# A change to a kernel

A Trainium2 kernel in Tile. Each change is traced through the code before it is run; then its result is given, and at the end why.

## The inputs

From the reference program:

~~~python
kernel_name = 'mk_seq_preln_d2_jaxref_r4_53f6dd'
~~~

The reference program's inputs, by name, type and shape:

~~~text
L0_attn_x: float32 [4, 1024, 256]
L0_attn_ln_w: float32 [256]
L0_attn_ln_b: float32 [256]
L0_attn_Wi: float32 [64, 256]
L0_attn_bi: float32 [64]
L0_attn_Wf: float32 [64, 256]
L0_attn_bf: float32 [64]
L0_attn_Wz: float32 [64, 256]
L0_attn_bz: float32 [64]
L0_attn_Wo: float32 [64, 256]
L0_attn_bo: float32 [64]
L0_attn_Wp: float32 [256, 64]
L0_attn_bp: float32 [256]
L0_ffn_w12: float32 [8, 1024, 256]
L0_ffn_w3: float32 [8, 256, 512]
L0_ffn_gate_w: float32 [8, 256]
L1_attn_Q: float32 [64, 256, 16]
L1_attn_K: float32 [64, 256, 16]
L1_attn_V: float32 [64, 256, 16]
L1_attn_W: float32 [256, 64, 16]
L1_ffn_gate_w: bfloat16 [32, 256]
L1_ffn_bias: float32 [32]
L1_ffn_W1: bfloat16 [32, 256, 128]
L1_ffn_W3: bfloat16 [32, 256, 128]
L1_ffn_W2: bfloat16 [32, 128, 256]
L1_ffn_sw1: bfloat16 [128, 256]
L1_ffn_sw3: bfloat16 [128, 256]
L1_ffn_sw2: bfloat16 [256, 128]
~~~

## The kernel

This version passes the check below. Parts that the changes do not touch are left out, as marked.

~~~python
from contextlib import ExitStack
import concourse.bass as bass
import concourse.tile as tile
from concourse import mybir
from concourse._compat import with_exitstack
from concourse.masks import make_identity
F32 = mybir.dt.float32
BF16 = mybir.dt.bfloat16
I32 = mybir.dt.int32
AF = mybir.ActivationFunctionType
ALU = mybir.AluOpType
AX = mybir.AxisListType
PSUM = bass.MemoryType.PSUM
DRAM = bass.MemoryType.DRAM
P = 128
B, S, D = 4, 1024, 256
NC_ = D // P
NT = S // P
TT = B * NT
EPS = 1e-5
N0 = 64
E0, H0, K0 = 8, 512, 2
QROWS = B * S + P
NQ_A = -(-(B * S - E0 * (P - 1)) // P)
NQ_1 = (B * S + E0 * (P - 1)) // P
NQT = (B * S * K0 + E0 * (P - 1)) // P
NH, DH = 16, 64
# ... lines 28 to 35 stand in the diff
def block_kernel(
    ctx: ExitStack,
    tc: tile.TileContext,
    x_in,
    ln_wb,
    w_gates,
# ... lines 42 to 56 left out
    s_w1,
    s_w3,
    s_w2,
    out,
):
    nc = tc.nc
    const = ctx.enter_context(tc.tile_pool(name="const", bufs=1))
    xres = ctx.enter_context(tc.tile_pool(name="xres", bufs=1))
# ... lines 65 to 74 stand in the diff
            for b in (2 * pr, 2 * pr + 1):
                half = slice(hf * NT // 2, (hf + 1) * NT // 2)
                nc.sync.dma_start(out=x[b][:, half, :D], in_=x_view[b][:, half, :])
    ident = const.tile([P, P], F32, name="ident")
# ... lines 79 to 84 stand in the diff
        nc.vector.reciprocal(r, r)
        return r
    def ln_stats(pool, b, name):
        mv = pool.tile([P, NT, 2], F32, name=f"mv_{name}", tag="ln_mv")
        for i in range(NT):
            st = pool.tile([P, 6], F32, name=f"st_{name}_{i}", tag="ln_st")
            nc.vector.bn_stats(st, x[b][:, i, :D])
            nc.vector.bn_aggr(mv[:, i, :], st)
        return mv, rstd(pool, mv[:, :, 1], name)
    def normalized_T(pool, ps_pool, ps_tag, b, mv, r, name, evacuate, keep=None, bufs=None):
        for g in range(NT // 4):
            pts = [
                ps_pool.tile([P, 512], F32, name=f"pt_{name}_{g}_{c}", tag=ps_tag)
                for c in range(NC_)
            ]
            for q in range(4):
                i = 4 * g + q
                xn = pool.tile([P, D], F32, name=f"xn_{name}_{i}", tag="ln_xn", bufs=bufs)
                nc.vector.tensor_scalar(
                    xn, x[b][:, i, :D], mv[:, i, 0:1], r[:, i : i + 1], ALU.subtract, ALU.mult
                )
                if keep is not None:
                    keep(i, xn)
                for c in range(NC_):
                    nc.tensor.transpose(
                        pts[c][:, q * P : (q + 1) * P], xn[:, c * P : (c + 1) * P], ident
                    )
# ... lines 112 to 126 stand in the diff
        mid = ph.enter_context(tc.tile_pool(name="l2_mid", bufs=2))
        sm = ph.enter_context(tc.tile_pool(name="l2_small", bufs=2))
        ps_t = ph.enter_context(tc.tile_pool(name="l2_pst", bufs=2, space=PSUM))
        ps_h = ph.enter_context(tc.tile_pool(name="l2_psh", bufs=1, space=PSUM))
        ps_y = ph.enter_context(tc.tile_pool(name="l2_psy", bufs=1, space=PSUM))
        mixer = ExitStack()
        ps_g = mixer.enter_context(tc.tile_pool(name="l1_psg", bufs=2, space=PSUM))
        big = mixer.enter_context(tc.tile_pool(name="l1_big", bufs=1))
        NU = NT
        HT0 = NT // 2
        HS = S // 2
# ... lines 138 to 147 left out
        nc.scalar.dma_start(out=bp_t, in_=b_p.partition_broadcast(P))
        gate0_t = wff.tile([P, NC_, E0], F32, name="gate0_t")
        nc.scalar.dma_start(out=gate0_t, in_=gate0)
        w12_t = wff.tile([P, E0, NC_, 2 * H0], F32, name="w12_t")
        w3_t = wff.tile([P, E0, H0 // P, D], F32, name="w3_t")
        for e in range(E0):
            nc.sync.dma_start(out=w12_t[:, e], in_=w12[e])
# ... lines 155 to 168 stand in the diff
        def iota_f(name, n, step, base, channel):
            ti = rt.tile([P, n], I32, name=f"{name}_i", tag=f"iota_{n}")
            nc.gpsimd.iota(ti, pattern=[[step, n]], base=base, channel_multiplier=channel)
            tf = rt.tile([P, n], F32, name=name)
            nc.gpsimd.tensor_copy(tf, ti)
            return tf
        base1 = iota_f("base1", E0, QROWS, 1, 0)
        whole = iota_f("whole", B * S // P, P, 0, 0)
        tile_no = iota_f("tile_no", NQT, 1, 0, 0)
        expert_no = iota_f("expert_no", E0, 1, 0, 0)
        lane = iota_f("lane", E0, 0, -1, 1)
        runs = {}
        slots = rt.tile([P, TT, E0], F32, name="slots0")
        chosen = rt.tile([P, K0, TT], F32, name="chosen")
        prob = keep0.tile([P, K0, TT], F32, name="prob0")
# ... lines 184 to 195 stand in the diff
                in_=src, in_offset=None,
            ).ins
            for before in sent[-LAG + 1 :]:
                tc.declare_no_dep(i, before, reason="different rows")
            if len(sent) >= LAG:
                wait_for(i, sent[-LAG].name, "lag")
            sent.append(i)
        def stats(u, name):
            pr, hf = units0[u]
# ... lines 205 to 211 stand in the diff
            for par in range(2):
                r = sm.tile([P, HT0], F32, name=f"r_{name}_{par}", tag="r", bufs=4)
                nc.scalar.activation(r, var[par], AF.Sqrt, bias=eps_t)
                nc.vector.reciprocal(out[par], r)
        def transposed(u, name, evacuate):
            tiles = tiles_of(u)
            for par in range(2):
                xns = []
# ... lines 220 to 226 stand in the diff
                for c in range(NC_):
                    pt = ps_t.tile([P, HS], F32, name=f"pt_{name}_{par}_{c}", tag="t")
                    for q in range(HT0):
                        nc.tensor.transpose(
                            pt[:, q * P : (q + 1) * P], xns[q][:, c * P : (c + 1) * P], ident
                        )
                    evacuate(c, par, pt)
        carry = {}
        def tiles_of(u):
            pr, hf = units0[u]
            return [(2 * pr + par, hf * HT0 + q) for par in range(2) for q in range(HT0)]
        def l1_unit(u):
            pr, hf = units0[u]
            nm = f"l1_{u}"
            var = stats(u, nm)
            r1 = [sm.tile([P, HT0], F32, name=f"r1_{u}_{par}", tag=f"r1_{par}") for par in range(2)]
# ... lines 243 to 250 left out
            xT = xtp.tile([P, 2, NC_, HS], F32, name=f"l1_xT{u}", tag="xT")
# ... lines 252 to 320 left out
        def l2_route(u):
# ... lines 322 to 325 left out
            xT = xtp.tile([P, 2, NC_, HS], F32, name=f"l2_xT{u}", tag="xT")
# ... lines 327 to 338 left out
            top = sm.tile([P, NU, 8], F32, name=f"top_{u}", tag="top")
            rep = sm.tile([P, NU, 2 * E0], F32, name=f"rep_{u}", tag="rep")
# ... lines 341 to 347 left out
            t0 = u * NU
            ts = slice(t0, t0 + NU)
            run = sm.tile([P, NU + 1, E0], F32, name=f"run_{u}", tag="run")
# ... lines 351 to 357 left out
            pp = ps_t.tile([P, NU, E0], F32, name=f"pos_{u}", tag="t")
            nc.tensor.matmul(pp, lower, msk, start=True, stop=False)
            nc.tensor.matmul(pp, ones, run[:, :NU, :], start=False, stop=True)
            slot = slots[:, ts, :]
            nc.vector.tensor_add(slot, pp, base1.unsqueeze(1).to_broadcast([P, NU, E0]))
            nc.vector.tensor_mul(slot, slot, msk)
            srt = sm.tile([P, NU, 8], F32, name=f"srt_{u}", tag="srt")
            for n in range(NU):
                nc.vector.max(srt[:, n, :], slot[:, n, :])
            for k in range(K0):
                nc.vector.tensor_scalar(row[:, k, ts], srt[:, :, k], 1.0, None, ALU.subtract)
# ... lines 369 to 375 stand in the diff
            nc.vector.tensor_mul(pr, pr, msk)
            den = sm.tile([P, NU], F32, name=f"den_{u}", tag="den")
            nc.vector.tensor_reduce(den, pr, AX.X, ALU.add)
            nc.vector.reciprocal(den, den)
            nc.vector.tensor_mul(pr, pr, den.unsqueeze(2).to_broadcast([P, NU, E0]))
            for k in range(K0):
                pk = sm.tile([P, NU, E0], F32, name=f"pk_{u}_{k}", tag="pk")
                nc.vector.tensor_tensor(
                    pk, slot, srt[:, :, k : k + 1].to_broadcast([P, NU, E0]), ALU.is_equal
                )
                nc.vector.tensor_mul(pk, pk, pr)
                nc.vector.tensor_reduce(prob[:, k, ts], pk, AX.X, ALU.add)
        def l2_lengths(u, name):
            pn = ps_t.tile([P, E0], F32, name=f"pn_{name}", tag="t")
            nc.tensor.matmul(pn, ones, runs[u][:, NU, :], start=True, stop=True)
            return pn
# ... lines 392 to 398 stand in the diff
            )
            cnt = rt.tile([P, E0], F32, name=f"cnt_{name}")
            nc.vector.tensor_reduce(cnt, more, AX.X, ALU.add)
            return cnt
        def l2_cum(cnt, name):
            n = cnt.shape[-1]
            cum = rt.tile([P, n], F32, name=f"cum_{name}")
            nc.vector.tensor_tensor_scan(cum, ones[:, :n], cnt, 0.0, ALU.mult, ALU.add)
            return cum
        def l2_shift(cum, cnt, start, base, name):
            sh = rt.tile([P, E0], F32, name=f"shift_{name}")
# ... lines 410 to 483 left out
        def l2_load(t, src, n):
            xg = mid.tile([P, D + 2], F32, name=f"xg0_{t}", tag="xg", bufs=5)
# ... lines 486 to 492 left out
            for before in sent[n - LAG : n]:
                wait_for(i, before.name, "rows of the queue")
# ... lines 495 to 502 left out
            xgT = mid.tile([P, NC_, P], F32, name=f"xgT0_{t}", tag="xgT", bufs=3)
            nc.vector.tensor_copy(xgT, pt)
            return xgT
        pace = [None]
# ... lines 507 to 511 left out
            ph1 = ps_h.tile([P, H0], F32, name=f"ph1_{t}", tag="h1")
# ... lines 513 to 520 left out
            hid = mid.tile([P, H0], F32, name=f"hid0_{t}", tag="hid")
# ... lines 522 to 537 left out
            ys = mid.tile([P, D], F32, name=f"ys0_{t}", tag="ys", bufs=4)
# ... lines 539 to 543 left out
        def l2_experts(tiles, behind):
            n = len(tiles)
            xgs = {j: l2_load(j, *tiles[j][1:]) for j in range(AHEAD0)}
            xgTs, hids, hidTs = {}, {}, {}
# ... lines 548 to 550 left out
            for t in range(n + 2):
# ... lines 552 to 555 left out
                if 1 <= t <= n:
                    hidTs[t - 1] = l2_hidden_T(t - 1, hids[t - 1][0])
                if t == T_LATE:
                    mixer.close()
                    late.append(ph.enter_context(tc.tile_pool(name="l2_psl", bufs=2, space=PSUM)))
                bank = ps_y.tile([P, 2, D], F32, name=f"pxy_{t}", tag="y")
                if t >= 2:
                    py = bank[:, 1]
                    if t >= T_LATE:
                        py = late[0].tile([P, D], F32, name=f"py_{t}", tag="py")
                    l2_out(t - 2, hidTs.pop(t - 2), hids.pop(t - 2)[1], py)
# ... lines 567 to 577 stand in the diff
                        ap=back_i[:, k, col + n : col + n + 1], axis=0
                    ),
                ).ins
                if k == 0:
                    wait_for(gather, behind_inst.name, "two gathers a step")
                ygs.append(yg)
            def add():
                for k in range(K0):
                    nc.vector.scalar_tensor_tensor(
                        x[b][:, i, :D], ygs[k], prob[:, k, u * NU + n : u * NU + n + 1],
                        x[b][:, i, :D], ALU.mult, ALU.add,
                    )
            return add
# ... lines 591 to 611 left out
        back1 = l2_back(slice(0, 2 * NU), 2 * NU, [shA, shB1], [done], "1")
# ... lines 613 to 621 left out
        zero = sm.tile([P, D + 2], F32, name="zero1", tag="xn", bufs=4)
# ... lines 623 to 627 left out
        cumB = l2_cum(seg, "B")
        shB2 = l2_shift(cumB[:, E0:], seg[:, E0:], cnt1, NQ_A, "B2")
        half = (NQT - NQ_A) // 2
        listed.append(l2_tiles(cumB, [shB1, shB2], NQ_A, 0, half, "B"))
        listed.append(l2_tiles(cumB, [shB1, shB2], NQ_A, half, NQT - NQ_A - half, "C"))
        back2 = l2_back(slice(2 * NU, 4 * NU), 2 * NU, [shA, shB1, shB2], [done, cnt1], "2")
        first = in_sequence(0)
        adds = {}
        def behind(t):
# ... lines 637 to 647 stand in the diff
            for j in range(exp_i.shape[-1])
        ]
# ... lines 650 to 658 stand in the diff
        mid = ph.enter_context(tc.tile_pool(name="l3_mid", bufs=2))
        ps_s = ph.enter_context(tc.tile_pool(name="l3_pss", bufs=4, space=PSUM))
        ps_t = ph.enter_context(tc.tile_pool(name="l3_pst", bufs=2, space=PSUM))
        ps_a = ph.enter_context(tc.tile_pool(name="l3_psa", bufs=2, space=PSUM))
        NP = NH // 2
        HT = NT // 2
        ident_b = wat.tile([P, P], BF16, name="ident_b")
        nc.vector.tensor_copy(ident_b, ident)
        mask = wat.tile([P, HT * P], F32, name="mask_a")
        nc.gpsimd.memset(mask, 0.0)
        nc.gpsimd.affine_select(
            out=mask[:, 3 * P :], in_=mask[:, 3 * P :], compare_op=ALU.is_ge, fill=-MASKED, base=0,
            pattern=[[-1, P]], channel_multiplier=1,
# ... lines 672 to 674 left out
        nc.gpsimd.iota(sel_i, pattern=[[6, NT], [1, 2], [2, 3]], base=0, channel_multiplier=-1)
# ... lines 676 to 684 left out
        for cols in (slice(0, P), slice(P, NH * DH)):
# ... lines 686 to 733 left out
                    m = sm.tile([P, 2], F32, name=f"nm_{nm}_{i}_{par}", tag="nm", bufs=8)
# ... lines 735 to 819 left out
        paced = []
        GROUPS = [(0, 1), (2, 3), (4,), (5,), (6,), (7,)]
        units = [(b, p, g) for b in range(B) for p in range(NP) for g in range(len(GROUPS))]
        qs, ks, vs, ls, ys, pas, pes, pTs = {}, {}, {}, {}, {}, {}, {}, {}
        def project(b, p, what):
            if what == 0:
                qs[b, p] = l3_project(b, p, xTs[b], "q", wq_t, -1.0 / 256.0)
            elif what == 1:
                ks[b, p] = l3_project(b, p, xTs[b], "k", wk_t, 1.0)
            else:
                vs[b, p] = l3_project_v(b, p, xTs[b])
        for what in range(3):
            project(0, 0, what)
        n = len(units)
# ... lines 834 to 849 stand in the diff
            if 1 <= u <= n:
                b, p, g = units[u - 1]
                pTs[u - 1] = l3_transpose(f"{b}_{p}_{g}", GROUPS[g], pes.pop(u - 1))
            if u >= 2:
                b, p, g = units[u - 2]
                tiles = GROUPS[g]
                hf = tiles[0] // HT
                if tiles[0] % HT == 0:
                    pas[hf] = ps_a.tile([P, 512], F32, name=f"pa_{b}_{p}_{hf}", tag="a")
# ... lines 859 to 1106 stand in the diff
    def chunks(w):
        return w.reshape(NC_, P, -1).transpose(1, 0, 2)
    a = "L0_attn_"
    arrays = {
        "x_in": g[a + "x"],
        "ln_wb": np.stack([g[a + "ln_w"], g[a + "ln_b"]], -1).reshape(NC_, P, 2).transpose(1, 0, 2),
# ... lines 1113 to 1147 left out
~~~

## The check

Each version is built for the chip and then run in the instruction-level simulator with its race detector on. The run must end, and the outputs must be finite and agree with the reference within bounds. A version can fail by a data race, a semaphore race, a deadlock, NaN or inf, wrong values, a read of memory that it has not written, or a refusal by the build. The simulator fills memory that was never written with NaN and refuses most reads of bytes that still belong to an earlier tile. Tile gives a tile its slot at its first write; tiles of one tag take their slots in the order in which the code first writes them, while other ready work may be reordered; a deadlock over slots is found when the kernel is built.

## Change 1, to the kernel above

~~~diff
--- before.py
+++ after.py
@@ -28,8 +28,8 @@
 E1, I1, K1 = 32, 128, 4
 CAP = 2 * (2 * 512) * K1 // E1
 NSLOT = E1 * CAP
-NJ = NSLOT // P
-NTAB = 8
+XP = D + 2 + K1 + 1
+FAR = 1 << 20
 LOWEST = -3.0e38
 MASKED = -1.0e30
 @with_exitstack
@@ -65,10 +65,9 @@
     dram = ctx.enter_context(tc.tile_pool(name="dram", bufs=1, space=DRAM))
     x_view = x_in.rearrange("b (i p) d -> b p i d", p=P)
     out_view = out.rearrange("b (i p) d -> b p i d", p=P)
-    x = [xres.tile([P, NT, D + 2], F32, name=f"x{b}", tag=f"x{b}") for b in range(B)]
+    x = [xres.tile([P, NT, XP], F32, name=f"x{b}", tag=f"x{b}") for b in range(B)]
     xtp = ctx.enter_context(tc.tile_pool(name="xT", bufs=2))
     taken = ExitStack()
-    ygp = taken.enter_context(tc.tile_pool(name="yg0", bufs=4))
     keep0 = taken.enter_context(tc.tile_pool(name="keep0", bufs=1))
     for pr in range(B // 2):
         for hf in range(2):
@@ -79,6 +78,14 @@
     make_identity(nc, ident)
     eps_t = const.tile([P, 1], F32, name="eps_t")
     nc.gpsimd.memset(eps_t, EPS)
+    lower = const.tile([P, P], F32, name="lower0")
+    nc.gpsimd.memset(lower, 1.0)
+    nc.gpsimd.affine_select(
+        out=lower, in_=lower, compare_op=ALU.is_gt, fill=0.0, base=0,
+        pattern=[[1, P]], channel_multiplier=-1,
+    )
+    ones = const.tile([P, P], F32, name="ones0")
+    nc.gpsimd.memset(ones, 1.0)
     def rstd(pool, var, name):
         r = pool.tile([P, NT], F32, name=f"r_{name}", tag="ln_r")
         nc.scalar.activation(r, var, AF.Sqrt, bias=eps_t)
@@ -112,15 +119,21 @@
             for c in range(NC_):
                 evacuate(c, g * 512, pts[c])
     xTs = {}
-    def l3_prepare(b, sm, ps, tag):
+    def l3_prepare(b, sm, ps, tag, bufs):
         nm = f"l3_{b}"
         mv, r = ln_stats(sm, b, nm)
         xT = xtp.tile([P, NC_, S], F32, name=f"l3_xT{b}", tag="xT")
         normalized_T(
             sm, ps, tag, b, mv, r, nm,
-            lambda c, t0, pt: nc.vector.tensor_copy(xT[:, c, t0 : t0 + 512], pt),
+            lambda c, t0, pt: nc.vector.tensor_copy(xT[:, c, t0 : t0 + 512], pt), bufs=bufs,
         )
         return xT
+    def wait_for(i, name, why):
+        tc.add_manual_dep(
+            i, name,
+            mybir.DependencyInfo(mybir.DependencyClass.Sync, mybir.DependencyReason.DATA),
+            reason=why,
+        )
     with ExitStack() as ph:
         wff = ph.enter_context(tc.tile_pool(name="w_ffn", bufs=1))
         rt = ph.enter_context(tc.tile_pool(name="l2_route", bufs=1))
@@ -155,14 +168,6 @@
             nc.sync.dma_start(out=w3_t[:, e], in_=w3[e])
         xe_d = dram.tile([E0 * QROWS + P, D + 2], F32, name="xe_d")
         yq_d = dram.tile([NQT * P, D], F32, name="yq_d")
-        lower = rt.tile([P, P], F32, name="lower0")
-        nc.gpsimd.memset(lower, 1.0)
-        nc.gpsimd.affine_select(
-            out=lower, in_=lower, compare_op=ALU.is_gt, fill=0.0, base=0,
-            pattern=[[1, P]], channel_multiplier=-1,
-        )
-        ones = rt.tile([P, P], F32, name="ones0")
-        nc.gpsimd.memset(ones, 1.0)
         zero = sm.tile([P, D + 2], F32, name="zero0", tag="xn", bufs=4)
         nc.gpsimd.memset(zero, 0.0)
         nc.sync.dma_start(out=xe_d[E0 * QROWS :, :], in_=zero)
@@ -184,12 +189,6 @@
         row = rt.tile([P, K0, TT], I32, name="row0")
         LAG = 8
         sent = []
-        def wait_for(i, name, why):
-            tc.add_manual_dep(
-                i, name,
-                mybir.DependencyInfo(mybir.DependencyClass.Sync, mybir.DependencyReason.DATA),
-                reason=why,
-            )
         def scatter(idx, src):
             i = nc.gpsimd.indirect_dma_start(
                 out=xe_d, out_offset=bass.IndirectOffsetOnAxis(ap=idx, axis=0),
@@ -205,7 +204,7 @@
             for b, i in tiles_of(u):
                 st = sm.tile([P, 6], F32, name=f"st_{name}_{b}_{i}", tag="st", bufs=4)
                 nc.vector.bn_stats(st, x[b][:, i, :D])
-                nc.vector.bn_aggr(x[b][:, i, D:], st)
+                nc.vector.bn_aggr(x[b][:, i, D : D + 2], st)
             half = slice(hf * HT0, (hf + 1) * HT0)
             return [x[2 * pr + par][:, half, D + 1] for par in range(2)]
         def rstd0(var, out, name):
@@ -220,7 +219,7 @@
                 for b, i in tiles[par * HT0 : (par + 1) * HT0]:
                     xn = sm.tile([P, D + 2], F32, name=f"xn_{name}_{b}_{i}", tag="xn", bufs=4)[:, :D]
                     nc.vector.tensor_scalar(
-                        xn, x[b][:, i, :D], x[b][:, i, D : D + 1], x[b][:, i, D + 1 :],
+                        xn, x[b][:, i, :D], x[b][:, i, D : D + 1], x[b][:, i, D + 1 : D + 2],
                         ALU.subtract, ALU.mult,
                     )
                     xns.append(xn)
@@ -369,7 +368,7 @@
                 nc.vector.tensor_copy(chosen[:, k, ts], srt[:, :, k])
             for n, (b, i) in enumerate(tiles):
                 for k in range(K0):
-                    scatter(row[:, k, t0 + n : t0 + n + 1], x[b][:, i, :])
+                    scatter(row[:, k, t0 + n : t0 + n + 1], x[b][:, i, : D + 2])
             pr = sm.tile([P, NU, E0], F32, name=f"pr_{u}", tag="pr")
             nc.vector.tensor_sub(pr, sc[:, :, :E0], top[:, :, 0:1].to_broadcast([P, NU, E0]))
             nc.scalar.activation(pr, pr, AF.Exp)
@@ -392,7 +391,8 @@
         def l2_count(pn, op, name):
             n = 2 * NU + 1 if op == ALU.is_le else 4 * NU
             first = 1 if op == ALU.is_le else 0
-            more = rt.tile([P, E0, n - first], F32, name=f"more_{name}", tag="more")
+            more = sm.tile([P, D + 2], F32, name=f"more_{name}", tag="xn", bufs=4)
+            more = more[:, : E0 * (n - first)].rearrange("p (e n) -> p e n", e=E0)
             nc.vector.tensor_tensor(
                 more, whole[:, first:n].unsqueeze(1).to_broadcast([P, E0, n - first]),
                 pn.unsqueeze(2).to_broadcast([P, E0, n - first]), op,
@@ -567,11 +567,11 @@
                 if t + 2 < n:
                     xgTs[t + 2] = l2_rows_T(t + 2, xgs.pop(t + 2), bank)
                 behind(t)
-        def l2_take(u, n, back_i, col, rows, behind_inst):
+        def l2_take(u, n, back_i, col, rows, behind_inst, pool, tag):
             b, i = tiles_of(u)[n]
             ygs = []
             for k in range(K0):
-                yg = ygp.tile([P, D], F32, name=f"yg0_{u}_{n}_{k}", tag="yg")
+                yg = pool.tile([P, D], F32, name=f"yg0_{u}_{n}_{k}", tag=tag, bufs=4)
                 gather = nc.gpsimd.indirect_dma_start(
                     out=yg, out_offset=None, in_=yq_d[: rows * P, :],
                     in_offset=bass.IndirectOffsetOnAxis(
@@ -637,11 +637,11 @@
             j = t - NQ_1 - 1
             if 0 <= j < len(first):
                 u, n = first[j]
-                adds[j] = l2_take(u, n, back1, u * NU, NQ_1, pace[0])
+                adds[j] = l2_take(u, n, back1, u * NU, NQ_1, pace[0], mid, "yg")
             if 2 <= j < len(first) + 2:
                 adds.pop(j - 2)()
             if j == NT + 4:
-                xTs[0] = l3_prepare(0, sm, ps_t, "t")
+                xTs[0] = l3_prepare(0, sm, ps_t, "t", 2)
         tiles = [
             (exp_i[0:1, j : j + 1], src_i[0:1, j : j + 1], n)
             for (exp_i, src_i), n in zip(listed, (nsent1, len(sent), len(sent)))
@@ -650,9 +650,178 @@
         with tc.manual_schedule(engines={mybir.EngineType.PE}):
             l2_experts(tiles, behind)
         later = [
-            (lambda inst, u=u, n=n: l2_take(u, n, back2, (u - 2) * NU, NQT, inst))
+            (lambda inst, pool, u=u, n=n: l2_take(u, n, back2, (u - 2) * NU, NQT, inst, pool, "ln_xn"))
             for u, n in in_sequence(2)
         ]
+    l4 = ctx.enter_context(tc.tile_pool(name="l4", bufs=1, side="right"))
+    l4s = ctx.enter_context(tc.tile_pool(name="l4_small", bufs=1, side="right"))
+    xs_d = dram.tile([NSLOT, XP], F32, name="xs_d")
+    yt_d = dram.tile([B * S * K1, D], F32, name="yt_d")
+    gate1_t = l4.tile([P, NC_, E1], F32, name="gate1_t")
+    nc.gpsimd.dma_start(out=gate1_t, in_=gate1)
+    sw1_t = l4.tile([P, NC_, I1], F32, name="sw1_t")
+    nc.gpsimd.dma_start(out=sw1_t, in_=s_w1)
+    sw3_t = l4.tile([P, NC_, I1], F32, name="sw3_t")
+    nc.gpsimd.dma_start(out=sw3_t, in_=s_w3)
+    sw2_t = l4.tile([P, D], F32, name="sw2_t")
+    nc.gpsimd.dma_start(out=sw2_t, in_=s_w2)
+    bias1_t = l4.tile([P, E1], F32, name="bias1_t")
+    nc.sync.dma_start(out=bias1_t, in_=bias1.partition_broadcast(P))
+    def l4_iota(name, n, step, base, channel):
+        ti = l4s.tile([P, n], I32, name=f"{name}_i", tag=f"iota{n}")
+        nc.gpsimd.iota(ti, pattern=[[step, n]], base=base, channel_multiplier=channel)
+        tf = l4.tile([P, n], F32, name=name)
+        nc.vector.tensor_copy(tf, ti)
+        return tf
+    slot1 = l4_iota("slot1", E1, CAP, 1, 0)
+    slot_no = l4_iota("slot_no", NSLOT // P, P, 1, 1)
+    choice = l4_iota("choice", K1, 1, -FAR, 0)
+    tok4 = l4_iota("tok4", TT, K1 * P, 0, K1)
+    for b in range(B):
+        nc.vector.tensor_copy(x[b][:, :, XP - 1], tok4[:, b * NT : (b + 1) * NT])
+    zeros1 = l4s.tile([P, 512], F32, name="zeros1", tag="shid", bufs=2)[:, :XP]
+    nc.gpsimd.memset(zeros1, 0.0)
+    xs_rows = xs_d.rearrange("(g p j) w -> g p j w", p=P, j=8)
+    for g in range(NSLOT // (8 * P)):
+        nc.sync.dma_start(out=xs_rows[g], in_=zeros1.unsqueeze(1).to_broadcast([P, 8, XP]))
+    yt_rows = yt_d.rearrange("(t p k) d -> t p k d", p=P, k=K1)
+    for t in range(TT):
+        nc.sync.dma_start(out=yt_rows[t], in_=zeros1[:, :D].unsqueeze(1).to_broadcast([P, K1, D]))
+    gates1 = l4.tile([P, TT, K1], F32, name="gates1")
+    class Scatters:
+        LAG = 8
+        def __init__(self, out, bound):
+            self.out, self.bound, self.sent = out, bound, []
+        def __call__(self, idx, src):
+            i = nc.gpsimd.indirect_dma_start(
+                out=self.out, out_offset=bass.IndirectOffsetOnAxis(ap=idx, axis=0),
+                in_=src, in_offset=None, bounds_check=self.bound, oob_is_err=False,
+            ).ins
+            for before in self.sent[-self.LAG + 1 :]:
+                tc.declare_no_dep(i, before, reason="different rows")
+            if len(self.sent) >= self.LAG:
+                wait_for(i, self.sent[-self.LAG].name, "lag")
+            self.sent.append(i)
+        def wait(self, i):
+            for before in self.sent[-self.LAG :]:
+                wait_for(i, before.name, "rows")
+    to_slots = Scatters(xs_d, NSLOT - 1)
+    to_tokens = Scatters(yt_d, B * S * K1 - 1)
+    runs1 = []
+    hid1 = {}
+    def l4_route(b, h, sm, ps, tag):
+        nm = f"l4_{b}_{h}"
+        HT = NT // 2
+        half = slice(h * HT, (h + 1) * HT)
+        for i in range(h * HT, (h + 1) * HT):
+            st = l4s.tile([P, 6], F32, name=f"st_{nm}_{i}", tag="st1")
+            nc.vector.bn_stats(st, x[b][:, i, :D])
+            nc.vector.bn_aggr(x[b][:, i, D : D + 2], st)
+        r = l4s.tile([P, HT], F32, name=f"r_{nm}", tag="r1")
+        nc.scalar.activation(r, x[b][:, half, D + 1], AF.Sqrt, bias=eps_t)
+        nc.vector.reciprocal(x[b][:, half, D + 1], r)
+        pts = [ps.tile([P, 512], F32, name=f"pt_{nm}_{c}", tag=tag) for c in range(NC_)]
+        for i in range(h * HT, (h + 1) * HT):
+            xn = sm.tile([P, D], F32, name=f"xn_{nm}_{i}", tag="ln_xn", bufs=4)
+            nc.vector.tensor_scalar(
+                xn, x[b][:, i, :D], x[b][:, i, D : D + 1], x[b][:, i, D + 1 : D + 2],
+                ALU.subtract, ALU.mult,
+            )
+            for c in range(NC_):
+                q = i % HT
+                nc.tensor.transpose(
+                    pts[c][:, q * P : (q + 1) * P], xn[:, c * P : (c + 1) * P], ident
+                )
+        xT = l4s.tile([P, NC_, 512], F32, name=f"xT_{nm}", tag="xT1")
+        for c in range(NC_):
+            nc.scalar.copy(xT[:, c, :], pts[c])
+        pl = ps.tile([P, HT, E1], F32, name=f"pl_{nm}", tag=tag)
+        for q in range(HT):
+            for c in range(NC_):
+                nc.tensor.matmul(
+                    pl[:, q, :], xT[:, c, q * P : (q + 1) * P], gate1_t[:, c, :],
+                    start=(c == 0), stop=(c == NC_ - 1),
+                )
+        score = l4s.tile([P, HT, E1], F32, name=f"score_{nm}", tag="score")
+        nc.scalar.activation(score, pl, AF.Sigmoid)
+        selx = l4s.tile([P, HT, E1 + 8], F32, name=f"selx_{nm}", tag="selx")
+        nc.vector.memset(selx[:, :, E1:], LOWEST)
+        nc.vector.tensor_add(
+            selx[:, :, :E1], score, bias1_t.unsqueeze(1).to_broadcast([P, HT, E1])
+        )
+        top = l4s.tile([P, HT, 8], F32, name=f"top_{nm}", tag="top1")
+        for q in range(HT):
+            nc.vector.max(top[:, q, :], selx[:, q, :E1])
+        nc.vector.memset(top[:, :, K1:], LOWEST)
+        rep = l4s.tile([P, HT, E1 + 8], F32, name=f"rep_{nm}", tag="rep1")
+        for q in range(HT):
+            nc.vector.match_replace(rep[:, q, :], top[:, q, :], selx[:, q, :], LOWEST)
+        mask = l4s.tile([P, HT, E1], F32, name=f"mask_{nm}", tag="mask1")
+        nc.vector.tensor_scalar(mask, rep[:, :, :E1], LOWEST, None, ALU.is_equal)
+        run = l4s.tile([P, HT + 1, E1], F32, name=f"run_{nm}", tag="run1", bufs=2)
+        if runs1:
+            nc.vector.tensor_copy(run[:, 0, :], runs1[-1][:, HT, :])
+        else:
+            nc.vector.memset(run[:, 0, :], 0.0)
+        runs1.append(run)
+        for q in range(HT):
+            nc.vector.tensor_add(run[:, q + 1, :], run[:, q, :], mask[:, q, :])
+        pp = ps.tile([P, HT, E1], F32, name=f"pos_{nm}", tag=tag)
+        nc.tensor.matmul(pp, lower, mask, start=True, stop=False)
+        nc.tensor.matmul(pp, ones, run[:, :HT, :], start=False, stop=True)
+        slot = l4s.tile([P, HT, E1], F32, name=f"slot_{nm}", tag="slot1")
+        nc.vector.tensor_add(slot, pp, slot1.unsqueeze(1).to_broadcast([P, HT, E1]))
+        free = l4s.tile([P, HT, E1], F32, name=f"free_{nm}", tag="free1")
+        nc.vector.scalar_tensor_tensor(free, pp, float(CAP), mask, ALU.is_lt, ALU.mult)
+        nc.vector.tensor_mul(slot, slot, free)
+        srt = l4s.tile([P, HT, 8], F32, name=f"srt_{nm}", tag="srt1")
+        for q in range(HT):
+            nc.vector.max(srt[:, q, :], slot[:, q, :])
+        srt = srt[:, :, :K1]
+        nc.vector.tensor_copy(x[b][:, half, D + 2 : D + 2 + K1], srt)
+        none = l4s.tile([P, HT, K1], F32, name=f"none_{nm}", tag="none1")
+        nc.vector.tensor_scalar(none, srt, 0.0, float(NSLOT + 1), ALU.is_equal, ALU.mult)
+        nc.vector.tensor_add(none, none, srt)
+        row = l4s.tile([P, HT, K1], I32, name=f"row_{nm}", tag="row1")
+        nc.vector.tensor_scalar(row, none, 1.0, None, ALU.subtract)
+        for q in range(HT):
+            for k in range(K1):
+                to_slots(row[:, q, k : k + 1], x[b][:, h * HT + q, :XP])
+        gsum = l4s.tile([P, HT], F32, name=f"gsum_{nm}", tag="gsum1")
+        nc.vector.tensor_mul(score, score, mask)
+        nc.vector.tensor_reduce(gsum, score, AX.X, ALU.add)
+        nc.vector.tensor_scalar_max(gsum, gsum, 1e-12)
+        nc.vector.reciprocal(gsum, gsum)
+        nc.vector.tensor_mul(score, score, gsum.unsqueeze(2).to_broadcast([P, HT, E1]))
+        for k in range(K1):
+            eq = l4s.tile([P, HT, E1], F32, name=f"eq_{nm}_{k}", tag="eq1")
+            nc.vector.tensor_tensor(
+                eq, slot, srt[:, :, k : k + 1].to_broadcast([P, HT, E1]), ALU.is_equal
+            )
+            nc.vector.tensor_mul(eq, eq, score)
+            nc.vector.tensor_reduce(
+                gates1[:, b * NT + h * HT : b * NT + (h + 1) * HT, k], eq, AX.X, ALU.add
+            )
+        p1 = ps.tile([P, 512], F32, name=f"s1_{nm}", tag=tag)
+        p3 = ps.tile([P, 512], F32, name=f"s3_{nm}", tag=tag)
+        for w, pt in ((sw1_t, p1), (sw3_t, p3)):
+            for c in range(NC_):
+                nc.tensor.matmul(pt, w[:, c, :], xT[:, c, :], start=(c == 0), stop=(c == NC_ - 1))
+        hid = l4s.tile([P, 512], F32, name=f"sh_{nm}", tag="shid", bufs=2)
+        nc.scalar.activation(hid, p1, AF.Silu)
+        nc.vector.tensor_mul(hid, hid, p3)
+        hid1[b, h] = hid
+    def l4_shared(b, h, ps, tag):
+        hid = hid1.pop((b, h))
+        for th in range(2):
+            py = ps.tile([P, 2, D], F32, name=f"sy_{b}_{h}_{th}", tag=tag)
+            for tq in range(2):
+                t = 2 * th + tq
+                nc.tensor.matmul(
+                    py[:, tq, :], hid[:, t * P : (t + 1) * P], sw2_t, start=True, stop=True
+                )
+            i = h * (NT // 2) + 2 * th
+            nc.vector.tensor_add(x[b][:, i : i + 2, :D], py, x[b][:, i : i + 2, :D])
     with ExitStack() as ph:
         wat = ph.enter_context(tc.tile_pool(name="w_att", bufs=1))
         sm = ph.enter_context(tc.tile_pool(name="l3_small", bufs=3))
@@ -834,16 +1003,20 @@
         added = []
         for u in range(n + 2):
             if 1 <= u <= len(later):
-                added.append(later[u - 1](paced[-1]))
+                added.append(later[u - 1](paced[-1], sm))
             if 3 <= u < len(later) + 3:
                 added.pop(0)()
             if u < n:
                 b, p, g = units[u]
+                if b > 0 and p == 0 and g in (2, 4):
+                    l4_route(b - 1, g // 2 - 1, sm, ps_t, "t")
+                if b > 0 and p == 4 and g in (0, 2):
+                    l4_shared(b - 1, g // 2, ps_s, "s")
                 if g == 0:
                     ls[b, p] = sm.tile([P, NT, 2, 2], F32, name=f"l_{b}_{p}", tag="l")
                 pes[u] = l3_scores(f"{b}_{p}", GROUPS[g], qs[b, p], ks[b, p], ls[b, p])
                 if p == NP - 2 and g == 0 and b + 1 < B:
-                    xTs[b + 1] = l3_prepare(b + 1, sm, ps_t, "t")
+                    xTs[b + 1] = l3_prepare(b + 1, sm, ps_t, "t", 4)
                 nb, np_ = divmod(b * NP + p + 1, NP)
                 if 2 <= g <= 4 and nb < B:
                     project(nb, np_, g - 2)
@@ -859,248 +1032,118 @@
                 l3_values(tiles, pTs.pop(u - 2), vs[b, p], pas[hf])
                 if tiles[-1] % HT == HT - 1:
                     if hf == 0:
-                        ys[b, p] = mid.tile([P, S], F32, name=f"y_{b}_{p}", tag="y", bufs=NP + 2)
+                        ys[b, p] = mid.tile([P, S], F32, name=f"y_{b}_{p}", tag="y", bufs=NP)
                     nc.scalar.copy(ys[b, p][:, hf * 512 : (hf + 1) * 512], pas[hf])
                 if g == len(GROUPS) - 1:
                     y = ys[b, p]
                     l3_norm(f"{b}_{p}", ls[b, p], [y[:, :512], y[:, 512:]])
                     if p == NP - 1:
                         l3_out(b, [ys[b, pp] for pp in range(NP)])
+                        if b == B - 1:
+                            for h in range(2):
+                                l4_route(b, h, sm, ps_t, "t")
     taken.close()
     with ExitStack() as ph:
-        wmo = ph.enter_context(tc.tile_pool(name="w_moe", bufs=1))
-        one = ph.enter_context(tc.tile_pool(name="l4_one", bufs=1))
-        sm = ph.enter_context(tc.tile_pool(name="l4_small", bufs=3))
+        wmo = ph.enter_context(tc.tile_pool(name="w_moe", bufs=3))
         mid = ph.enter_context(tc.tile_pool(name="l4_mid", bufs=2))
         ps_t = ph.enter_context(tc.tile_pool(name="l4_pst", bufs=2, space=PSUM))
         ps_h = ph.enter_context(tc.tile_pool(name="l4_psh", bufs=2, space=PSUM))
         ps_y = ph.enter_context(tc.tile_pool(name="l4_psy", bufs=2, space=PSUM))
-        gate1_t = wmo.tile([P, NC_, E1], F32, name="gate1_t")
-        nc.gpsimd.dma_start(out=gate1_t, in_=gate1)
-        sw1_t = wmo.tile([P, NC_, I1], F32, name="sw1_t")
-        nc.gpsimd.dma_start(out=sw1_t, in_=s_w1)
-        sw3_t = wmo.tile([P, NC_, I1], F32, name="sw3_t")
-        nc.gpsimd.dma_start(out=sw3_t, in_=s_w3)
-        sw2_t = wmo.tile([P, D], F32, name="sw2_t")
-        nc.gpsimd.dma_start(out=sw2_t, in_=s_w2)
-        bias1_t = wmo.tile([P, E1], F32, name="bias1_t")
-        nc.sync.dma_start(out=bias1_t, in_=bias1.partition_broadcast(P))
         def l4_weights(g):
             es = slice(8 * g, 8 * g + 8)
             tiles = []
             for nm, src, shape in (
                 ("w1", e_w1, [P, 8, NC_, I1]), ("w3", e_w3, [P, 8, NC_, I1]), ("w2", e_w2, [P, 8, D])
             ):
-                w = wmo.tile(shape, F32, name=f"{nm}_g{g}", tag=f"{nm}_g", bufs=3)
+                w = wmo.tile(shape, F32, name=f"{nm}_g{g}", tag=f"{nm}_g")
                 nc.gpsimd.dma_start(out=w, in_=src[:, es])
                 tiles.append(w)
             return tiles
         ew = {g: l4_weights(g) for g in range(3)}
-        lower = wmo.tile([P, P], F32, name="lower")
-        nc.gpsimd.memset(lower, 1.0)
-        nc.gpsimd.affine_select(
-            out=lower, in_=lower, compare_op=ALU.is_gt, fill=0.0, base=0,
-            pattern=[[1, P]], channel_multiplier=-1,
-        )
-        ones = wmo.tile([P, P], F32, name="ones")
-        nc.gpsimd.memset(ones, 1.0)
-        eid_i = wmo.tile([P, E1], I32, name="eid_i")
-        nc.gpsimd.iota(eid_i, pattern=[[2, E1]], base=1, channel_multiplier=0)
-        eid = wmo.tile([P, E1], F32, name="eid")
-        nc.vector.tensor_copy(eid, eid_i)
-        tok_i = wmo.tile([P, TT], I32, name="tok_i")
-        nc.gpsimd.iota(tok_i, pattern=[[P, TT]], base=0, channel_multiplier=1)
-        xl_d = dram.tile([B * S, D], F32, name="xl_d")
-        ye_d = dram.tile([NSLOT + 1, D], F32, name="ye_d")
-        tabs = [dram.tile([NSLOT, 2], F32, name=f"tab{k}") for k in range(NTAB)]
-        zero = wmo.tile([P, 2 * NJ], F32, name="zero")
-        nc.vector.memset(zero, 0.0)
-        for tb in tabs:
-            nc.sync.dma_start(out=tb.rearrange("(p j) w -> p (j w)", p=P), in_=zero)
-        zrow = wmo.tile([1, D], F32, name="zrow")
-        nc.vector.memset(zrow, 0.0)
-        nc.sync.dma_start(out=ye_d[NSLOT : NSLOT + 1, :], in_=zrow)
-        xl_view = xl_d.rearrange("(i p) d -> p i d", p=P)
-        score = one.tile([P, TT, E1], F32, name="score")
-        selx = one.tile([P, TT, E1 + 8], F32, name="selx")
-        nc.vector.memset(selx[:, :, E1:], LOWEST)
-        top4 = one.tile([P, TT, 8], F32, name="top4")
-        mask = one.tile([P, TT, E1], F32, name="mask")
-        for b in range(B):
-            nm = f"l4_{b}"
-            mv, r = ln_stats(sm, b, nm)
-            xT = xtp.tile([P, NC_, S], F32, name=f"l4_xT{b}", tag="xT")
-            normalized_T(
-                sm, ps_t, "t", b, mv, r, nm,
-                lambda c, t0, pt, xT=xT: nc.vector.tensor_copy(xT[:, c, t0 : t0 + 512], pt),
-                keep=lambda i, xn, b=b: nc.sync.dma_start(out=xl_view[:, b * NT + i, :], in_=xn),
+        xs_view = xs_d.rearrange("(e c p) w -> e p c w", c=CAP // P, p=P)
+        def l4_load(e):
+            xg = mid.tile([P, 2, XP], F32, name=f"xg_{e}", tag="xg", bufs=4)
+            to_slots.wait(nc.sync.dma_start(out=xg, in_=xs_view[e]).ins)
+            return xg
+        def l4_rows_T(e, xg):
+            for s in range(2):
+                nc.vector.tensor_scalar(
+                    xg[:, s, :D], xg[:, s, :D], xg[:, s, D : D + 1], xg[:, s, D + 1 : D + 2],
+                    ALU.subtract, ALU.mult,
+                )
+            eq = mid.tile([P, 2, K1], F32, name=f"heq_{e}", tag="heq")
+            nc.vector.tensor_tensor(
+                eq, xg[:, :, D + 2 : D + 2 + K1],
+                slot_no[:, 2 * e : 2 * e + 2].unsqueeze(2).to_broadcast([P, 2, K1]), ALU.is_equal,
             )
-            pl = ps_t.tile([P, NT, E1], F32, name=f"pl_{b}", tag="t")
-            for i in range(NT):
-                for c in range(NC_):
-                    nc.tensor.matmul(
-                        pl[:, i, :], xT[:, c, i * P : (i + 1) * P], gate1_t[:, c, :],
-                        start=(c == 0), stop=(c == NC_ - 1),
-                    )
-            ts = slice(b * NT, (b + 1) * NT)
-            nc.scalar.activation(score[:, ts, :], pl, AF.Sigmoid)
-            nc.vector.tensor_add(
-                selx[:, ts, :E1], score[:, ts, :], bias1_t.unsqueeze(1).to_broadcast([P, NT, E1])
-            )
-            rep = mid.tile([P, NT, E1 + 8], F32, name=f"l4_rep{b}", tag="rep")
-            for i in range(NT):
-                nc.vector.max(top4[:, b * NT + i, :], selx[:, b * NT + i, :E1])
-            nc.vector.memset(top4[:, ts, K1:], LOWEST)
-            for i in range(NT):
-                t = b * NT + i
-                nc.vector.match_replace(rep[:, i, :], top4[:, t, :], selx[:, t, :], LOWEST)
-            nc.vector.tensor_scalar(mask[:, ts, :], rep[:, :, :E1], LOWEST, None, ALU.is_equal)
-            for blk in range(2):
-                cols = slice(blk * 512, blk * 512 + 512)
-                p1 = ps_h.tile([P, 512], F32, name=f"s1_{b}_{blk}", tag="h1")
-                p3 = ps_h.tile([P, 512], F32, name=f"s3_{b}_{blk}", tag="h3")
-                for w, pt in ((sw1_t, p1), (sw3_t, p3)):
-                    for c in range(NC_):
-                        nc.tensor.matmul(
-                            pt, w[:, c, :], xT[:, c, cols], start=(c == 0), stop=(c == NC_ - 1)
-                        )
-                hid = mid.tile([P, 512], F32, name=f"sh_{b}_{blk}", tag="shid")
-                nc.scalar.activation(hid, p1, AF.Silu)
-                nc.vector.tensor_mul(hid, hid, p3)
-                for th in range(2):
-                    py = ps_y.tile([P, 2, D], F32, name=f"sy_{b}_{blk}_{th}", tag="y")
-                    for tq in range(2):
-                        t = 2 * th + tq
-                        nc.tensor.matmul(
-                            py[:, tq, :], hid[:, t * P : (t + 1) * P], sw2_t, start=True, stop=True
-                        )
-                    i = blk * 4 + 2 * th
-                    nc.vector.tensor_add(x[b][:, i : i + 2, :D], py, x[b][:, i : i + 2, :D])
-        gate = one.tile([P, TT, E1], F32, name="gate")
-        nc.vector.tensor_mul(gate, score, mask)
-        gsum = one.tile([P, TT], F32, name="gsum")
-        nc.vector.tensor_reduce(gsum, gate, AX.X, ALU.add)
-        nc.vector.tensor_scalar_max(gsum, gsum, 1e-12)
-        nc.vector.reciprocal(gsum, gsum)
-        nc.vector.tensor_mul(gate, gate, gsum.unsqueeze(2).to_broadcast([P, TT, E1]))
-        run = one.tile([P, TT, E1], F32, name="run")
-        nc.vector.memset(run[:, 0, :], 0.0)
-        for t in range(TT - 1):
-            nc.vector.tensor_add(run[:, t + 1, :], run[:, t, :], mask[:, t, :])
-        slot = one.tile([P, TT, E1], F32, name="slot")
-        hi = one.tile([P, TT, E1], F32, name="hi")
-        for hf in range(2):
-            ts = slice(hf * 16, hf * 16 + 16)
-            pp = ps_h.tile([P, 16, E1], F32, name=f"pos_{hf}", tag="h1")
-            nc.tensor.matmul(pp, lower, mask[:, ts, :], start=True, stop=False)
-            nc.tensor.matmul(pp, ones, run[:, ts, :], start=False, stop=True)
-            nc.vector.tensor_copy(slot[:, ts, :], pp)
-        nc.vector.scalar_tensor_tensor(mask, slot, float(CAP), mask, ALU.is_lt, ALU.mult)
-        nc.vector.tensor_scalar(hi, slot, float(P), float(1 - P * NJ), ALU.is_ge, ALU.mult)
-        nc.vector.scalar_tensor_tensor(slot, slot, float(NJ), hi, ALU.mult, ALU.add)
-        nc.vector.tensor_add(slot, slot, eid.unsqueeze(1).to_broadcast([P, TT, E1]))
-        nc.vector.tensor_mul(slot, slot, mask)
-        srt = one.tile([P, TT, 8], F32, name="srt")
-        for t in range(TT):
-            nc.vector.max(srt[:, t, :], slot[:, t, :])
-        pack = one.tile([P, TT, K1, 2], F32, name="pack")
-        nc.vector.tensor_copy(pack[:, :, :, 0], tok_i.unsqueeze(2).to_broadcast([P, TT, K1]))
-        for g in range(8):
-            ts = slice(4 * g, 4 * g + 4)
-            for k in range(K1):
-                eq = sm.tile([P, 4, E1], F32, name=f"eq_{g}_{k}", tag="eq")
-                nc.vector.tensor_tensor(
-                    eq, slot[:, ts, :], srt[:, ts, k : k + 1].to_broadcast([P, 4, E1]), ALU.is_equal
-                )
-                nc.vector.tensor_mul(eq, eq, gate[:, ts, :])
-                nc.vector.tensor_reduce(pack[:, ts, k, 1], eq, AX.X, ALU.add)
-        none = one.tile([P, TT, K1], F32, name="none")
-        nc.vector.tensor_scalar(none, srt[:, :, :K1], 0.0, float(NSLOT + 1), ALU.is_equal, ALU.mult)
-        nc.vector.tensor_add(none, none, srt[:, :, :K1])
-        row = one.tile([P, TT, K1], I32, name="row")
-        nc.vector.tensor_scalar(row, none, 1.0, None, ALU.subtract)
-        for t in range(TT):
-            for k in range(K1):
-                tb = tabs[(t % 2) * K1 + k]
-                nc.gpsimd.indirect_dma_start(
-                    out=tb,
-                    out_offset=bass.IndirectOffsetOnAxis(ap=row[:, t, k : k + 1], axis=0),
-                    in_=pack[:, t, k, :],
-                    in_offset=None,
-                    bounds_check=NSLOT - 1,
-                    oob_is_err=False,
-                )
-        tab_s = one.tile([P, NTAB, 2 * NJ], F32, name="tab_s")
-        for n, tb in enumerate(tabs):
-            nc.sync.dma_start(out=tab_s[:, n, :], in_=tb.rearrange("(p j) w -> p (j w)", p=P))
-        info = one.tile([P, NJ, 2], F32, name="info")
-        nc.vector.tensor_reduce(
-            info.rearrange("p j w -> p (j w)"), tab_s.rearrange("p n f -> p f n"), AX.X, ALU.add
-        )
-        tok = one.tile([P, NJ], I32, name="tok")
-        nc.vector.tensor_copy(tok, info[:, :, 0])
-        ye_view = ye_d[:NSLOT, :].rearrange("(p j) d -> p j d", p=P)
-        def l4_gather(e):
-            xg = mid.tile([P, 2, D], F32, name=f"xg_{e}", tag="xg", bufs=4)
-            for c in range(2):
-                nc.gpsimd.indirect_dma_start(
-                    out=xg[:, c, :],
-                    out_offset=None,
-                    in_=xl_d,
-                    in_offset=bass.IndirectOffsetOnAxis(ap=tok[:, 2 * e + c : 2 * e + c + 1], axis=0),
-                )
-            return xg
-        def l4_expert(e, xg):
-            w1g, w3g, w2g = ew[e // 8]
-            eg = e % 8
-            xgT = mid.tile([P, NC_, CAP], F32, name=f"xgT_{e}", tag="xgT")
+            nc.vector.tensor_mul(eq, eq, choice.unsqueeze(1).to_broadcast([P, 2, K1]))
+            to = mid.tile([P, 2], F32, name=f"to_{e}", tag="to")
+            nc.vector.tensor_reduce(to, eq, AX.X, ALU.add)
+            to_i = mid.tile([P, 2], I32, name=f"to_i_{e}", tag="to_i", bufs=4)
+            nc.vector.scalar_tensor_tensor(to_i, to, float(FAR), xg[:, :, XP - 1], ALU.add, ALU.add)
             pt = ps_t.tile([P, NC_, CAP], F32, name=f"ptg_{e}", tag="t")
             for c in range(NC_):
                 for s in range(2):
                     nc.tensor.transpose(
                         pt[:, c, s * P : (s + 1) * P], xg[:, s, c * P : (c + 1) * P], ident
                     )
-            nc.vector.tensor_copy(xgT, pt)
+            xgT = mid.tile([P, NC_, CAP], F32, name=f"xgT_{e}", tag="xgT")
+            nc.scalar.copy(xgT, pt)
+            return xgT, to_i
+        def l4_hidden(e, xgT):
+            w1g, w3g, _ = ew[e // 8]
             p1 = ps_h.tile([P, CAP], F32, name=f"e1_{e}", tag="h1")
             p3 = ps_h.tile([P, CAP], F32, name=f"e3_{e}", tag="h3")
             for w, pq in ((w1g, p1), (w3g, p3)):
                 for c in range(NC_):
                     nc.tensor.matmul(
-                        pq, w[:, eg, c, :], xgT[:, c, :], start=(c == 0), stop=(c == NC_ - 1)
+                        pq, w[:, e % 8, c, :], xgT[:, c, :], start=(c == 0), stop=(c == NC_ - 1)
                     )
             hid = mid.tile([P, CAP], F32, name=f"eh_{e}", tag="ehid")
             nc.scalar.activation(hid, p1, AF.Silu)
             nc.vector.tensor_mul(hid, hid, p3)
+            return hid
+        def l4_out(e, hid, to_i):
             py = ps_y.tile([P, 2, D], F32, name=f"ey_{e}", tag="y")
-            ys = mid.tile([P, 2, D], F32, name=f"ys_{e}", tag="ys")
             for s in range(2):
                 nc.tensor.matmul(
-                    py[:, s, :], hid[:, s * P : (s + 1) * P], w2g[:, eg, :], start=True, stop=True
-                )
-                nc.scalar.mul(ys[:, s, :], py[:, s, :], info[:, 2 * e + s, 1:2])
-            nc.sync.dma_start(out=ye_view[:, 2 * e : 2 * e + 2, :], in_=ys)
+                    py[:, s, :], hid[:, s * P : (s + 1) * P], ew[e // 8][2][:, e % 8, :],
+                    start=True, stop=True,
+                )
+            ys = mid.tile([P, 2, D], F32, name=f"ys_{e}", tag="ys", bufs=4)
+            nc.scalar.copy(ys, py)
+            for s in range(2):
+                to_tokens(to_i[:, s : s + 1], ys[:, s, :])
         AHEAD = 3
-        xgs = {e: l4_gather(e) for e in range(AHEAD)}
-        for e in range(E1):
+        xgs = {e: l4_load(e) for e in range(AHEAD)}
+        rows = {0: l4_rows_T(0, xgs.pop(0))}
+        hids = {}
+        for e in range(E1 + 1):
             if e + AHEAD < E1:
-                xgs[e + AHEAD] = l4_gather(e + AHEAD)
-            l4_expert(e, xgs.pop(e))
+                xgs[e + AHEAD] = l4_load(e + AHEAD)
+            if e < E1:
+                xgT, to_i = rows.pop(e)
+                hids[e] = l4_hidden(e, xgT), to_i
+            if e + 1 < E1:
+                rows[e + 1] = l4_rows_T(e + 1, xgs.pop(e + 1))
+            if e >= 1:
+                l4_out(e - 1, *hids.pop(e - 1))
             if e % 8 == 7 and e // 8 + 3 < E1 // 8:
                 ew[e // 8 + 3] = l4_weights(e // 8 + 3)
+        for h in range(2):
+            l4_shared(B - 1, h, ps_y, "y")
         for t in range(TT):
             b, i = divmod(t, NT)
-            yg = mid.tile([P, K1, D], F32, name=f"yg_{t}", tag="yg", bufs=3)
+            yg = mid.tile([P, K1, D], F32, name=f"yg_{t}", tag="yg", bufs=4)
+            to_tokens.wait(
+                nc.sync.dma_start(out=yg, in_=yt_rows[t]).ins
+            )
             for k in range(K1):
-                nc.gpsimd.indirect_dma_start(
-                    out=yg[:, k, :],
-                    out_offset=None,
-                    in_=ye_d,
-                    in_offset=bass.IndirectOffsetOnAxis(ap=row[:, t, k : k + 1], axis=0),
-                )
-            nc.vector.tensor_add(yg[:, 0:2, :], yg[:, 0:2, :], yg[:, 2:4, :])
-            nc.vector.tensor_add(yg[:, 0, :], yg[:, 0, :], yg[:, 1, :])
-            nc.vector.tensor_add(x[b][:, i, :D], x[b][:, i, :D], yg[:, 0, :])
-            nc.sync.dma_start(out=out_view[b][:, i, :], in_=x[b][:, i, :D])
+                nc.vector.scalar_tensor_tensor(
+                    x[b][:, i, :D], yg[:, k, :], gates1[:, t, k : k + 1], x[b][:, i, :D],
+                    ALU.mult, ALU.add,
+                )
+            nc.scalar.dma_start(out=out_view[b][:, i, :], in_=x[b][:, i, :D])
 def _layout(inputs):
     import numpy as np
     g = {k: np.asarray(v) for k, v in inputs.items()}
~~~

### Trace

1. Hunks in the diff's order.
- Constants: `NJ`, `NTAB` go; `XP = D + 2 + K1 + 1` = 263, `FAR` = 1048576.
- `x` widens from 258 to 263 columns; `ygp` goes.
- `lower`, `ones` move to `const`; `wait_for` moves outward; `l3_prepare` gets `bufs`.
- Slices of `x` become `D : D + 2`, `D + 1 : D + 2`, `: D + 2`.
- `more` moves to `sm` tag `xn`; `yg` takes a pool and tag.
- New right-side pools `l4`, `l4s`; DRAM `xs_d`, `yt_d`; class `Scatters`; `l4_route`, `l4_shared`.
- Attention loop calls these; `y` bufs 10 to 8.
- The MoE phase is rewritten: loads by slot, scatter to tokens, weighted sum.

2. Moved names. `ones` and `lower` are filled on GpSimd in `const` before any phase. `rstd`, `l2_cum` and the matmuls find them under the same Python names. `wait_for` is defined before `scatter`. Closed.

3. Widened `x`. Does an old open slice now take too much? `bn_aggr` writes two columns at `D : D + 2`; the pointer scalar is one column; the scatter source is 258 wide, matching `xe_d`. All three uses in the printed lines were cut.

4. `more` in tag `xn`: `is_le` needs 8*16 = 128 columns; the other operator 8*32 = 256; the tile has 258. Each is consumed by the reduce in the same function, so the four slots turn over.

5. `yg` on `ln_xn` with four bufs. Take 1 holds 2 slots, take 2 fills 4, take 3 (u=3) needs slots that the add popped after it in u=3 frees. Is that a cycle? The add of take 1 needs gathers 1, `x` and `prob`, runs on VectorE, and does not need take 3; the gather waits on the Pool queue. No cycle. Do other `ln_xn` writers get between? If `later` holds two units of 8 (`in_sequence` is left out), takes end at u=16 and adds at u=18; `l3_prepare(1)` comes at p=6, g=0, u=36; the first `l4_route` at u=50. All pass `bufs=4`. Separate in time.

6. `y` with 8 bufs. `l3_out(b, ...)` reads all eight at u-2 = the last unit of b; the first `ys[b+1, 0]` write is emitted later, with group (2,3) of the next head pair. Eight live at most.

7. Route timing. `l3_out(0)` is called at u=49; `l4_route(0, 0)` at u=50 (g=2), `l4_route(0, 1)` at u=52. Shared runs at p=4, g=0 and 2, after both. For b=3 the routes follow `l3_out` inside the loop, shared in the last phase. The body of `l3_out` is left out; its order with `x` follows from tracked accesses.

8. PSUM in attention: 4+2+2 banks unchanged. A route opens `pts` (2), `pl`, `pp`, `p1`, `p3` on `"t"` with two slots; each is evacuated by lines inside the same route that do not need a later tile. `pl[:, q, :]` has a group per q, each finished before the next `start`, so cleared bits harm no open sum. The Trainium skill's PSUM page says the first-matmul flag clears bits, not data, so finished columns stay.

9. `shid`, two bufs: `zeros1`, then `hid(0,0)`, then `hid(0,1)`, which needs `zeros1` released after the zeroing DMAs. `hid(1,0)` needs `hid(0,0)`, popped at p=4 of the preceding b. Last: both b=3 tiles wait for the final phase, with nothing after. Closed.

10. Numbers. `CAP` = 2*1024*4/32 = 256, `NSLOT` = 8192. `slot` = position + 256e + 1, zero where masked or over capacity. An absent choice has 0, becomes 8193, row 8192 > bound 8191, and is skipped. `slot_no[p, j]` = 1 + 128j + p; `xs_view` row (e,c,p) = 256e + 128c + p, the same slot minus 1. A match gives `to` = k - FAR, then `to_i` = k + 4*token, since `tok4` = 4*(128t + p). An empty row is all zeros, no match, `to_i` = 1048576 > 16383, skipped. All these are below 2^24, exact in fp32 as the Trainium skill's VectorE page requires.

11. Dropped choice: `eq` marks every zero slot, so its gate can pick up dropped experts' scores. It multiplies a `yt_d` row that was zeroed and never scattered: 0. The normaliser uses the mask before capacity, like the removed code.

12. Unwritten bytes. A scatter reads all 263 columns: `:D`, `bn_aggr` plus reciprocal at D..D+1, `srt` at D+2..D+5, `tok4` at column 262. `xs_d`: 8 zero DMAs of 1024 rows; `yt_d`: 32 of 512 rows. `gates1` gets every (half, k). No gap.

13. Scatter order. Scatter i drops seven predecessors and waits on i-8. Could scatter 1 lose its order after the zeros? Scatter 0 holds that wait on Pool; if scatter 1 follows it on that queue it is issued after the wait is met. Loads wait on the last eight, and each waited on its eighth predecessor, so all are covered by semaphores, as the Trainium skill's DMA page demands. Rows are unique within and across scatters. `to_tokens` is the same.

14. `x` rewritten by `l4_shared` while scatters read it? A tracked write after read; `xs_d` keeps the earlier row with its statistics.

15. MoE pipeline. `xg`: 0, 1, 2 loaded, e=0 loads 3, four live; e=1 loads 4 after rows of 0 are used. `ehid` holds e-1 and e. At e=7 `l4_weights(3)` is emitted before `l4_out(7)`, which still reads group 0's `w2`. A deadlock? The `w2` DMA on Pool waits for matmul 7; that needs `hid(7)`, and `py(5)` freed by a copy into `ys`, whose slot needs scatters of expert 1, earlier on Pool. Nothing behind the DMA is needed. At e=15 and on, no reload: 15//8+3 = 4. Banks 2+4+2 = 8.

16. Operands: each VectorE instruction has at most one PSUM input; GpSimd takes SBUF and DRAM only; every matmul output is at most 512 fp32. Space: about 18 KiB new on the right in attention against 12 KiB given back; the total cannot be formed.

17. Nothing found fails. The riskiest access is the scatter into `xs_d` and its load, closed by `to_slots.wait(...)`; next the late `w2` reader, closed by step 15. Space and unseen bodies remain. The forecast is that it passes.

Verdict before the run: it passes the check (chance of passing: 76 in 100).

### Result

The version passed the check. It also gave the right result on a Trainium2 chip.

## Why change 1 passed

A near version deadlocked:

~~~text
DeadlockException: Deadlock detected!
Tile run_l4_0_1_8846 (needed by I-8847, InstTensorCopy from kernel.py::763) is waiting for a slot of tag 'run1' of pool 'l4_small' (bufs=1); all of that tag's slots are held by run_l4_0_0_8558.
Tile xn_l3_2_4_11186 (needed by I-11187, InstTensorScalarPtr from kernel.py::110) is waiting for a slot of tag 'ln_xn' of pool 'l3_small' (bufs=4); all of that tag's slots are held by xn_l3_2_0_11166, xn_l3_2_1_11170, xn_l3_2_2_11174, xn_l3_2_3_11178.
Tile selx_l4_1_1_12545 (needed by I-12546, InstMemset from kernel.py::748) is waiting for a slot of tag 'selx' of pool 'l4_small' (bufs=1); all of that tag's slots are held by selx_l4_1_0_12257.
[cut]
~~~

From that version to this one:

~~~diff
--- before.py
+++ after.py
@@ -759,5 +759,5 @@
         mask = l4s.tile([P, HT, E1], F32, name=f"mask_{nm}", tag="mask1")
         nc.vector.tensor_scalar(mask, rep[:, :, :E1], LOWEST, None, ALU.is_equal)
-        run = l4s.tile([P, HT + 1, E1], F32, name=f"run_{nm}", tag="run1")
+        run = l4s.tile([P, HT + 1, E1], F32, name=f"run_{nm}", tag="run1", bufs=2)
         if runs1:
             nc.vector.tensor_copy(run[:, 0, :], runs1[-1][:, HT, :])
~~~

The tightest place is the running count carried between routes. `nc.vector.tensor_copy(run[:, 0, :], runs1[-1][:, HT, :])` is the first write of the new `run`, and it reads the previous one. A tile takes its slot at its first write, so the old and new tiles must hold slots together. `tag="run1", bufs=2` allows that. The third `run` reuses the first one's slot, whose last reader was the copy into the second, already done. The eight routes alternate over two slots.

The near version differs only by lacking `bufs=2`; pool `l4_small` then gives one slot. The message names the pair: `run_l4_0_1_8846`, needed by a tensor copy, waits while `run_l4_0_0_8558` holds the only slot. That copy is itself a reader of the holder, so the holder cannot be released before it. Route (0, 0) escapes because `runs1` is empty and its first write is a memset.

The waits on `ln_xn` and `selx` are likely knock-on stalls; the message does not link them to `run1`. The rule comes from the build's stated slot policy and the code, confirmed by the message.

The remaining correctness rests on exact slot numbers, unique rows, and the `Scatters` waits before each load.

The trace in hindsight. Step 2 is false on one point: it names `rstd` among the users of `ones` and `lower`, but its printed lines take only `eps_t`. Recounted against the code: 8193 and row 8192 in step 10, 1048576 against 16383, 8 and 32 zeroing DMAs in step 12, u=36, 49, 50 and 52, and about 18 KiB against 12 KiB in step 16.

Steps 10, 12, 13 and 15 carried the forecast. The trace walked the slots of `shid`, `ln_xn`, `y`, `xg` and the weights, but never `run1`, the one tag of the new code whose first write reads its predecessor. Step 8 passes over `pp`, whose matmul reads `run`, without asking for that slot.

Step 5 leaned on the left-out `in_sequence`, step 7 on the left-out body of `l3_out`. The pass settles the open space total and the late `w2` reader for this build.

To carry over. When a tile carries a value from one call to the next, check whether its first write reads the previous tile of the same tag; if so, that tag needs at least two slots, because both tiles are held during that write.
